# A change to a kernel

A Trainium2 kernel in Tile. Each change is traced through the code before it is run; then its result is given, and at the end why.

## The inputs

From the reference program:

~~~python
kernel_name = 'mk_conv_preact_d2_conv_nchw384_34fe19'
~~~

The reference program's inputs, by name, type and shape:

~~~text
x: float32 [8, 384, 64, 64]
L0_conv_norm_g: float32 [384]
L0_conv_norm_b: float32 [384]
L0_conv_qkv_w: float32 [384, 1152]
L0_conv_qkv_b: float32 [1152]
L0_conv_proj_w: float32 [384, 384]
L0_conv_proj_b: float32 [384]
L0_conv_rpb1: float32 [225, 4]
L0_conv_rpb2: float32 [225, 4]
L1_conv_fft_filter: float32 [384, 8, 5]
L1_conv_w_in: float32 [384, 384]
L1_conv_w_dw: float32 [384, 1, 3, 3]
L1_conv_w_out: float32 [384, 192]
~~~

## The kernel

This version passes the check below.

~~~python
from contextlib import ExitStack
import concourse.bass as bass
import concourse.tile as tile
from concourse import mybir
from concourse._compat import with_exitstack
F32 = mybir.dt.float32
AF = mybir.ActivationFunctionType
ALU = mybir.AluOpType
AX = mybir.AxisListType
P = 128
KC = 3
C = 384
WS = 8
SW = 64
ST = WS * SW
NS = SW // WS
HD = 48
SCALE = HD**-0.5
LN_EPS = 1e-5
GN_EPS = 1e-5
C_ID, C_ONES, C_GRP, C_FWD, C_INV, C_MASK = 0, 128, 256, 384, 512, 640
C_PICK = C_MASK + 3 * 64
N_CONST = C_PICK + 2
WAITS = 6.42, -38
FETCHES = {"qk_tile": 12, "v_tile": 24, "project": 12, "scores": 128, "apply": 128, "turn": 16,
           "ln_sums": 32, "mix": 12, "transform": 32, "back": 192, "finish": 48, "input_mean": 4,
           "input_std": 4, "second_mean": 4, "second_std": 4, "filter_weights": 4, "out_bias": 36,
           "qk_weights": 48, "spread_first": 16, "v_weights": 60}
RUN_AT = 208, 138
@with_exitstack
def block_kernel(ctx: ExitStack, tc: tile.TileContext, out, x, consts, fsel, wqk, wv, bqk, bv,
                 wp, bp, lng, lnb, rpb1, rpb2, w_in, w_dw, w_out, filt):
    nc = tc.nc
    B = x.shape[0]
    cp = ctx.enter_context(tc.tile_pool(name="const", bufs=1))
    sb = ctx.enter_context(tc.tile_pool(name="sb", bufs=1))
    small = ctx.enter_context(tc.tile_pool(name="small", bufs=4))
    ps = ctx.enter_context(tc.tile_pool(name="ps", bufs=4, space=bass.MemoryType.PSUM))
    dr = ctx.enter_context(tc.tile_pool(name="dr", bufs=2, space=bass.MemoryType.DRAM))
    def psum(name):
        return ps.tile([P, ST], F32, tag="gemm", name=name)
    def psum2(name):
        return ps.tile([P, 2, ST], F32, tag="att", bufs=2, name=name)
    fetched = {"count": 0, "empty": 0, "share": 0}
    def matmul(*args, **kw):
        tc.keep_in_program_order(nc.tensor.matmul(*args, **kw))
        fetched["count"] += 4
        n = min(fetched["empty"], fetched["share"])
        for _ in range(n):
            tc.keep_in_program_order(nc.tensor.nop(hint="empty"))
        fetched["empty"] -= n
        fetched["count"] += n
    def transpose(*args, **kw):
        tc.keep_in_program_order(nc.tensor.transpose(*args, **kw))
        fetched["count"] += 2
    def strip(tag, bufs, name):
        return sb.tile([P, KC, ST], F32, tag=tag, bufs=bufs, name=name)
    def row512(tag, bufs, name):
        return sb.tile([P, ST], F32, tag=tag, bufs=bufs, name=name)
    def rows_of(img, s):
        return img[:, s * WS:(s + 1) * WS, :].rearrange("(p k) h w -> p k (h w)", k=KC)
    cst = cp.tile([P, N_CONST], F32, name="cst")
    nc.sync.dma_start(out=cst, in_=consts)
    ln_sb = cp.tile([P, 2 * KC], F32, name="ln_sb")
    lng_sb, lnb_sb = ln_sb[:, 0:KC], ln_sb[:, KC:]
    nc.scalar.dma_start(out=lng_sb, in_=lng)
    nc.scalar.dma_start(out=lnb_sb, in_=lnb)
    ident = cst[:, C_ID:C_ID + P]
    ones_c = cst[:, C_ONES:C_ONES + P]
    grp = cst[:, C_GRP:C_GRP + P]
    fwd = cst[:, C_FWD:C_FWD + P]
    inv = cst[:, C_INV:C_INV + P]
    pick = cst[:, C_PICK:C_PICK + 2]
    eps_t = cp.tile([P, 1], F32, name="eps_t")
    nc.vector.memset(eps_t, LN_EPS)
    exp_t = cp.tile([P, 1], F32, name="exp_t")
    std_t = cp.tile([P, 1], F32, name="std_t")
    nc.scalar.activation(std_t, eps_t, AF.Sqrt)
    wqk_sb = cp.tile([P, KC, 6, P], F32, name="wqk_sb")
    raw_qk = []
    for t in range(2):
        raw = strip("oT", 2, f"wqk_raw{t}")
        nc.sync.dma_start(out=raw.rearrange("p k (j c) -> p k j c", c=P), in_=wqk[:, :, 4 * t:4 * t + 4, :])
        raw_qk.append(raw.rearrange("p k (b i c) -> p k b i c", b=2, c=P))
    wv_sb = cp.tile([P, KC, C], F32, name="wv_sb")
    wp_sb = cp.tile([P, KC, C], F32, name="wp_sb")
    wi_sb = cp.tile([P, KC, C], F32, name="wi_sb")
    first_x = []
    for s in range(NS):
        tag, bufs = ("x", 5) if s < 5 else (("xn", 1), ("ow", 1), ("y2", 1))[s - 5]
        t = strip(tag, bufs, f"x_first{s}")
        for k in (slice(0, KC),) if s < NS - 1 else (slice(0, 1), slice(1, 2), slice(2, 3)):
            nc.sync.dma_start(out=t[:, k], in_=rows_of(x[0], s)[:, k])
        first_x.append(t)
        if s == 1:
            nc.sync.dma_start(out=wv_sb, in_=wv)
    for dst, src in ((wp_sb, wp), (wi_sb, w_in)):
        nc.sync.dma_start(out=dst, in_=src)
    wo_sb = cp.tile([P, 2, C], F32, name="wo_sb")
    nc.sync.dma_start(out=wo_sb[:, 0, :], in_=w_out[0:P])
    for rows in (slice(0, 64), slice(64, P)):
        nc.sync.dma_start(out=wo_sb[rows, 1, :], in_=w_out[P:P + 64])
    blocks = []
    for j, t, hp, c in ((0, 0, 0, 0), (1, 1, 0, 32), (2, 0, 1, 64)):
        blocks += [(j, 0, 48, t, hp, 0), (j, 48, 16, t, hp, 96), (j, 64, 32, t, hp, 64)]
        blocks += [(1, 96, 16, 1, 1, 32), (1, 112, 16, 1, 1, 96)] if j == 1 else [(j, 96, 32, 1, 1, c)]
    by_branch = wqk_sb.rearrange("p k (b j) c -> p k b j c", b=2)
    in_order = tc.keep_in_program_order
    def pack_qk(br):
        for j, to, n, t, hp, of in blocks:
            nc.scalar.copy(by_branch[:, :, br, j, to:to + n], raw_qk[t][:, :, br, hp, of:of + n])
    bqk_sb = cp.tile([P, 6], F32, name="bqk_sb")
    vec = cp.tile([P, 2 * KC], F32, name="vec")
    bv_sb, bp_sb = vec[:, 0:KC], vec[:, KC:]
    for j, to, n, t, hp, of in blocks:
        nc.gpsimd.dma_start(out=bqk_sb[to:to + n].rearrange("p (b j) -> p b j", b=2)[:, :, j],
                            in_=bqk[of:of + n, 4 * t:4 * t + 4].rearrange("p (b i) -> p b i", b=2)[:, :, hp])
    nc.gpsimd.dma_start(out=bv_sb, in_=bv)
    nc.gpsimd.dma_start(out=bp_sb, in_=bp)
    dw_sb = cp.tile([P, KC, 9], F32, name="dw_sb")
    fsel_sb = cp.tile([40, P], F32, name="fsel_sb")
    filt_sb = sb.tile([40, C], F32, tag="t1", bufs=4, name="filt_sb")
    feff = cp.tile([P, C // 2], F32, name="feff")
    def filter_weights():
        pf = psum("pf")
        matmul(pf[:, 0:C], fsel_sb, filt_sb, start=True, stop=True)
        for h in range(2):
            nc.vector.tensor_copy(feff[h * 64:(h + 1) * 64], pf[h * 64:(h + 1) * 64, h * 192:(h + 1) * 192])
    bias_t, raw_bias = {}, []
    for br, tab in ((0, rpb1), (1, rpb2)):
        raw = sb.tile([P, 2, 64], F32, tag="t2", bufs=3, name=f"rpb_raw{br}")
        raw_bias.append(raw)
        for h in range(4):
            half = slice(h % 2 * 64, h % 2 * 64 + 64)
            for y2 in range(WS):
                nc.gpsimd.dma_start(
                    out=raw[half, h // 2, y2 * WS:(y2 + 1) * WS],
                    in_=bass.AP(tab.tensor, h * 225 + y2 * 15, [[15, 8], [1, 8], [1, 8]]),
                )
    for dst, src in ((fsel_sb, fsel), (filt_sb, filt), (dw_sb, w_dw)):
        nc.gpsimd.dma_start(out=dst, in_=src)
    def position_bias(br):
        t = cp.tile([P, 2, 64], F32, name=f"bias{br}")
        for hp in range(2):
            r = raw_bias[br][:, hp, :]
            rev = bass.AP(r.tensor, r.offset + 63, [list(r.ap[0]), [-1, 64]])
            tc.keep_in_program_order(nc.vector.tensor_copy(t[:, hp, :], rev))
        bias_t[br, 0, 0] = t
        t = bias_t[br, 0, 1] = cp.tile([P, 2, 64], F32, name=f"bias{br}_odd")
        for half in range(2):
            nc.vector.tensor_copy(t[64 - half * 64:P - half * 64], bias_t[br, 0, 0][half * 64:half * 64 + 64])
        for kind, odd in ((1, 0), (1, 1), (2, 1), (3, 1)) if br else ():
            t = cp.tile([P, 2, 64], F32, name=f"bias1_{kind}_{odd}")
            m = cst[:, C_MASK + (kind - 1) * 64:C_MASK + kind * 64]
            nc.vector.tensor_tensor(t, bias_t[1, 0, odd], m.unsqueeze(1).to_broadcast([P, 2, 64]), ALU.add)
            bias_t[1, kind, odd] = t
    bq_sb = cp.tile([P, 2, 6], F32, name="bq_sb")
    means, biases = {}, {}
    def all_biases():
        if not biases:
            biases["all"] = psum("pb")
        return biases["all"]
    def centre(w, *key):
        for k in range(KC):
            nc.scalar.activation(w[:, k], w[:, k], AF.Copy, scale=lng_sb[:, k:k + 1])
        pc = psum("pc")
        for k in range(KC):
            matmul(pc[:, 0:C], ones_c, w[:, k], start=(k == 0), stop=(k == KC - 1))
        means[key] = w, pc
    def take_off(*key):
        w, pc = means.pop(key)
        in_order(nc.vector.tensor_tensor(w, w, pc[:, 0:C].unsqueeze(1).to_broadcast([P, KC, C]), ALU.subtract))
    def qk_weights(br):
        pb = all_biases()[:, 3 * br:3 * br + 3]
        for j in range(3):
            for k in range(KC):
                matmul(pb[:, j:j + 1], wqk_sb[:, k, 3 * br + j, :], lnb_sb[:, k:k + 1],
                       start=(k == 0), stop=(k == KC - 1))
        centre(wqk_sb[:, :, 3 * br:3 * br + 3].rearrange("p k j c -> p k (j c)"), "qk", br)
    def qk_bias(br):
        own = bqk_sb[:, 3 * br:3 * br + 3]
        in_order(nc.vector.tensor_tensor(own, own, biases["all"][:, 3 * br:3 * br + 3], ALU.add))
        for i in range(2):
            in_order(nc.vector.tensor_scalar(bq_sb[:, i, 3 * br:3 * br + 3], own, pick[:, i:i + 1], None,
                                             ALU.mult))
    def v_weights():
        pv = biases["all"][:, 6:9]
        for lo, hi, kt, cols in ((0, P, 0, 0), (0, 64, 1, 192), (64, P, 1, 128), (0, P, 2, 256)):
            for k in range(KC):
                matmul(pv[lo:hi, kt:kt + 1], wv_sb[:, k, cols:cols + hi - lo], lnb_sb[:, k:k + 1],
                       start=(k == 0), stop=(k == KC - 1))
        centre(wv_sb, "v")
    def v_bias():
        in_order(nc.vector.tensor_tensor(bv_sb, bv_sb, biases["all"][:, 6:9], ALU.add))
    def out_bias():
        pp = psum("pp")
        for m in range(KC):
            for kt in range(KC):
                matmul(pp[:, m:m + 1], wp_sb[:, kt, m * P:(m + 1) * P], bv_sb[:, kt:kt + 1],
                       start=(kt == 0), stop=(kt == KC - 1))
        nc.vector.tensor_tensor(bp_sb, bp_sb, pp[:, 0:3], ALU.add)
    def strip_stats(st, s, t, first=False):
        for k in range(KC):
            i = nc.vector.bn_stats(st[:, s * KC + k, :], t[:, k, :])
            if first:
                tc.keep_in_program_order(i)
    def group_mean(st, name):
        mv = small.tile([P, 2], F32, tag="mv", name=f"mv_{name}")
        nc.vector.bn_aggr(mv, st)
        res = small.tile([P, 2], F32, tag="gs", name=f"gs_{name}")
        pm = psum(f"pm_{name}")
        matmul(pm[:, 0:1], grp, mv[:, 0:1], start=True, stop=True)
        nc.vector.tensor_copy(res[:, 0:1], pm[:, 0:1])
        tmp = small.tile([P, 2], F32, tag="gt", name=f"gt_{name}")
        nc.vector.tensor_tensor(tmp[:, 0:1], mv[:, 0:1], res[:, 0:1], ALU.subtract)
        nc.vector.tensor_tensor(tmp[:, 0:1], tmp[:, 0:1], tmp[:, 0:1], ALU.mult)
        nc.vector.tensor_tensor(tmp[:, 1:2], tmp[:, 0:1], mv[:, 1:2], ALU.add)
        return res, tmp
    def group_std(res, tmp, name):
        pv_ = psum(f"pv_{name}")
        matmul(pv_[:, 0:1], grp, tmp[:, 1:2], start=True, stop=True)
        sd = small.tile([P, 1], F32, tag="sd", name=f"sd_{name}")
        nc.scalar.activation(sd, pv_[:, 0:1], AF.Sqrt, bias=eps_t)
        nc.vector.reciprocal(res[:, 1:2], sd)
    def image_order(t):
        return t.rearrange("p (r w c) -> p w r c", r=WS, w=NS)
    def by_window(t):
        return t.rearrange("p (w r c) -> p w r c", w=NS, r=WS)
    plan = []
    def at(place, piece, *args):
        plan.append((place, len(plan), piece, args))
    xs, ys, y2s, qks, vs, os_, ots, x1s, zs = ({} for _ in range(9))
    z_bufs = [cp.tile([P, WS + 2, SW + 2], F32, name=f"z{i}") for i in range(7)]
    zs["count"] = 0
    for z in z_bufs:
        nc.gpsimd.memset(z[:, :, 0:1], 0.0)
        nc.gpsimd.memset(z[:, :, SW + 1:SW + 2], 0.0)
    v_bufs = [cp.tile([P, 16 * HD + 16], F32, name=f"v{i}") for i in range(2)]
    for v in v_bufs:
        nc.gpsimd.memset(v[:, 16 * HD:], 0.0)
    gs0, gs1, st0s, st1s, x1d = ({} for _ in range(5))
    def behind(i, other, kind, reason):
        tc.add_manual_dep(i.ins, other.ins.name, mybir.DependencyInfo(kind, mybir.DependencyReason.DATA),
                          reason=reason)
    def after_softmax(i):
        if "soft" in zs:
            behind(i, zs["soft"], mybir.DependencyClass.NoSync, "softmax first")
    def in_dense_work(i):
        if zs.get("gate"):
            behind(i, zs["gate"], mybir.DependencyClass.Sync, "transfer in dense work")
    def small_tiles(unit):
        pass
    def load(b, s, what):
        if b == 0 and (what == "stats" or what == "norm" and s < 3):
            xs[b, s, what] = first_x[s]
            return
        t = xs[b, s, what] = strip("x", 5, f"x_{what}_{b}_{s}")
        src = x1d[b][s] if what in ("mix", "finish") else rows_of(x[b], s)
        in_dense_work(nc.sync.dma_start(out=t, in_=src))
    def input_stats(b, s):
        if s == 0:
            st0s[b] = small.tile([P, NS * KC, 6], F32, tag="st0", bufs=1, name=f"st0_{b}")
        strip_stats(st0s[b], s, xs.pop((b, s, "stats")), b == 0)
    def input_mean(b):
        gs0[b], gs0[b, "var"] = group_mean(st0s[b], f"a{b}")
    def input_std(b):
        group_std(gs0[b], gs0[b, "var"], f"a{b}")
    def group_normal(b, s):
        t, gs = xs.pop((b, s, "norm")), gs0[b]
        y = ys[b, s] = strip("y", 3, f"y_{b}_{s}")
        for k in range(KC):
            nc.vector.tensor_scalar(by_window(y[:, k, :]), image_order(t[:, k, :]), gs[:, 0:1], gs[:, 1:2],
                                    ALU.subtract, ALU.mult)
        if summed(b, s):
            total = ys[b, s, "sum"] = t[:, 0, :]
            nc.vector.tensor_tensor(total, y[:, 0, :], y[:, 1, :], ALU.add)
            nc.vector.tensor_tensor(total, total, y[:, 2, :], ALU.add)
    def summed(b, s):
        return b > 0 or s > 2
    def ln_square(b, s):
        sq = ys[b, s, "sq"] = strip("sq", 1, f"sq_{b}_{s}")
        for k in (slice(0, KC),) if b + s else (slice(0, 1), slice(1, 2), slice(2, 3)):
            i = nc.scalar.activation(sq[:, k], ys[b, s][:, k], AF.Square)
            if b == 0 and s in (1, 2):
                behind(i, zs["first"], mybir.DependencyClass.NoSync, "the strip before first")
            after_out(i)
        for k in (1, 2) if summed(b, s) else ():
            nc.gpsimd.tensor_tensor(sq[:, 0, :], sq[:, 0, :], sq[:, k, :], ALU.add)
    def ln_sums(b, s):
        p = psum(f"ln_{b}_{s}")
        sq = ys.pop((b, s, "sq"))
        for to, t in ((0, ys[b, s]), (P, sq)):
            parts = [t[:, k, :] for k in range(KC)]
            if summed(b, s):
                parts = [sq[:, 0, :] if to else ys.pop((b, s, "sum"))]
            for k, part in enumerate(parts):
                for j in range(4):
                    matmul(p[32 * j:32 * (j + 1), to:to + P], ones_c[:, 0:32], part[:, j * P:(j + 1) * P],
                           start=(k == 0), stop=(k == len(parts) - 1))
        ys[b, s, "ln"] = p
    def ln_row(b, s):
        p = ys.pop((b, s, "ln"))
        m = sb.tile([P, 2 * P], F32, tag="lc", bufs=1, name=f"m_{b}_{s}")
        nc.scalar.copy(m, p[:, 0:2 * P])
        rc = sb.tile([P, P], F32, tag="lr", bufs=1, name=f"lr_{b}_{s}")
        i = nc.vector.tensor_tensor(rc, m[:, 0:P], m[:, 0:P], ALU.mult)
        if b == 0 and s < 2:
            in_order(i)
        nc.vector.tensor_tensor(rc, m[:, P:2 * P], rc, ALU.subtract)
        i = nc.scalar.activation(rc, rc, AF.Sqrt, bias=eps_t)
        if b + s:
            behind(nc.scalar.activation(exp_t, eps_t, AF.Exp), i, mybir.DependencyClass.NoSync, "table in time")
        nc.vector.reciprocal(rc, rc)
        if b == 0 and s < 2:
            zs["first"] = i
        if (b, s) == (0, 0):
            ys[b, s, "rc"] = rc
            return
        line = dr.tile([4, P], F32, tag="line", bufs=4, name=f"line_{b}_{s}")
        queue = nc.scalar if b == 0 and s < 2 else nc.sync
        queue.dma_start(out=line, in_=rc[0:P:32, :])
        rs = ys[b, s, "rs"] = row512("rs", 2, f"rs_{b}_{s}")
        queue.dma_start(out=rs, in_=bass.AP(line.tensor, line.offset, [[0, P], [1, ST]]))
    def spread_first():
        rs, rc = psum("rs_first"), ys.pop((0, 0, "rc"))
        for j in range(4):
            matmul(rs[:, j * P:(j + 1) * P], ident[:, 32 * j:32 * j + 1].to_broadcast([P, P]), rc,
                   start=True, stop=True)
        ys[0, 0, "rs"] = rs
    def ln_scale(b, s):
        y, rs = ys[b, s], ys.pop((b, s, "rs"))
        for k in (slice(0, KC),) if b + s else (slice(0, 1), slice(1, 2), slice(2, 3)):
            n = k.stop - k.start
            i = nc.vector.tensor_tensor(y[:, k], y[:, k], rs.unsqueeze(1).to_broadcast([P, n, ST]), ALU.mult)
            (after_softmax if b + s else in_order)(i)
    def shifted_half(b, s, half):
        if s < NS - 1:
            if half == 0:
                y2s[b, s] = strip("y2", 1, f"y2_{b}_{s}")
        elif half == 1:
            y2s[b, s] = strip("yw", 1, f"yw_{b}")
        dst = y2s[b, s].rearrange("p k (w r c) -> p k w r c", w=NS, r=WS)[:, :, :, 4 * half:4 * half + 4]
        y = ys[b, (s + half) % NS]
        src = y.rearrange("p k (w r c) -> p k w r c", w=NS, r=WS)[:, :, :, 4 - 4 * half:8 - 4 * half]
        nc.gpsimd.tensor_copy(dst[:, :, :, :, 0:4], src[:, :, :, :, 4:8])
        nc.gpsimd.tensor_copy(dst[:, :, 0:7, :, 4:8], src[:, :, 1:8, :, 0:4])
        nc.gpsimd.tensor_copy(dst[:, :, 7, :, 4:8], src[:, :, 0, :, 0:4])
    def qk_tile(b, s, br, t):
        y = y2s[b, s] if br else ys[b, s]
        nm = f"{b}_{s}_{br}"
        j = br * 3 + t
        pq = psum(f"pq_{nm}_{t}")
        for k in range(KC):
            matmul(pq, wqk_sb[:, k, j, :], y[:, k, :], start=(k == 0), stop=(k == KC - 1))
        def move(dst, to, of, n, bias, scale=1.0):
            return nc.scalar.activation(dst[to:to + n], pq[of:of + n], AF.Identity, bias=bias[of:of + n],
                                        scale=scale)
        if t == 0:
            for which in ("qab", "kab", "qcd", "kcd"):
                qks[b, s, br, which] = row512("qk", 5, f"{which}_{nm}")
        kcd, own = qks[b, s, br, "kcd"], bqk_sb[:, j:j + 1]
        if t == 1:
            d = qks[b, s, br, "kab"]
            move(d, 0, 0, 96, own)
            move(d, 96, 32, 32, own)
        else:
            d = qks[b, s, br, "qcd" if t else "qab"]
            move(d, 0, 0, 96, bq_sb[:, 0, j:j + 1], pick[0:96, 0:1])
            i = move(d, 96, 32, 32, bq_sb[:, 1, j:j + 1], pick[32:64, 1:2])
            if t == 0:
                zs["gate"] = i
        for to in ((0,), (32, 96), (64,))[t]:
            move(kcd, to, 96, 32, own)
    def v_tile(b, s, br, g):
        y = y2s[b, s] if br else ys[b, s]
        if g == 0:
            vs[b, s, br] = v_bufs[br]
        v = vs[b, s, br]
        pvv = psum(f"pvv_{b}_{s}_{br}_{g}")
        for i in range(2):
            pair = 2 * g + i
            for k in range(KC):
                matmul(pvv[:, i * 192:(i + 1) * 192], y[:, k, pair * P:(pair + 1) * P],
                                 wv_sb[:, k, br * 192:(br + 1) * 192], start=(k == 0), stop=(k == KC - 1))
        nc.scalar.copy(v[:, 384 * g:384 * (g + 1)], pvv[:, 0:384])
    def scores(b, s, br):
        pS = psum2(f"pS_{b}_{s}_{br}")
        for hp in range(2):
            q, k = (qks.pop((b, s, br, t + ("ab", "cd")[hp])) for t in "qk")
            for w in range(NS):
                tok = slice(w * 64, (w + 1) * 64)
                to = (hp * 4 + w // 2) * 64
                for par in range(2):
                    rows, half = slice(par * 64, (par + 1) * 64), (par + w) % 2
                    matmul(pS[half * 64:(half + 1) * 64, w % 2, to:to + 64], q[rows, tok], k[rows, tok],
                           start=True, stop=True)
        qks[b, s, br, "S"] = pS
    def weights(b, s, br):
        nm = f"{b}_{s}_{br}"
        pS = qks.pop((b, s, br, "S")).rearrange("p o (h w j) -> p o h w j", h=2, j=64)
        e = sb.tile([P, 2 * NS, 64], F32, tag="e", bufs=1, name=f"e_{nm}")
        e5 = e.rearrange("p (h w o) j -> p o h w j", h=2, o=2)
        row = 1 if (br == 1 and s == NS - 1) else 0
        spans = ((0, 0, 4, row),) + (((1, 0, 3, row), (1, 3, 4, 2 + row)) if br == 1 else ((1, 0, 4, row),))
        for odd, a, z, kind in spans:
            nc.vector.tensor_tensor(
                e5[:, odd, :, a:z, :], pS[:, odd, :, a:z, :],
                bias_t[br, kind, odd].unsqueeze(2).to_broadcast([P, 2, z - a, 64]), ALU.add)
        mx = small.tile([P, 2 * NS], F32, tag="mx", bufs=2, name=f"mx_{nm}")
        i = nc.vector.tensor_reduce(mx, e, AX.X, ALU.max)
        if br == 0 and "added" in zs:
            behind(i, zs.pop("added"), mybir.DependencyClass.NoSync, "residual first")
        zs["soft"] = nc.vector.tensor_tensor(e, e, mx.unsqueeze(2).to_broadcast([P, 2 * NS, 64]), ALU.subtract)
        qks[b, s, br, "e"] = e
    def exponent(b, s, br):
        e = qks[b, s, br, "e"]
        nc.scalar.activation(e, e, AF.Exp)
    def divide(b, s, br):
        e = qks[b, s, br, "e"]
        rc = small.tile([P, 2 * NS], F32, tag="rc", bufs=2, name=f"rc_{b}_{s}_{br}")
        nc.vector.tensor_reduce(rc, e, AX.X, ALU.add)
        nc.vector.reciprocal(rc, rc)
        zs["soft"] = nc.vector.tensor_tensor(e, e, rc.unsqueeze(2).to_broadcast([P, 2 * NS, 64]), ALU.mult)
    def turn(b, s, br):
        nm = f"{b}_{s}_{br}"
        e = qks.pop((b, s, br, "e"))
        pT = psum2(f"pT_{nm}")
        for i in range(NS):
            transpose(pT[:, i // 4, i % 4 * P:(i % 4 + 1) * P], e[:, 2 * i:2 * i + 2, :], ident)
        eT = sb.tile([P, 2, ST], F32, tag="eT", bufs=1, name=f"eT_{nm}")
        nc.scalar.copy(eT, pT)
        qks[b, s, br, "eT"] = eT
    def apply(b, s, br):
        eT, v = qks.pop((b, s, br, "eT")), vs.pop((b, s, br))
        pA = psum2(f"pA_{b}_{s}_{br}")
        for hp in range(2):
            for pair in range(4):
                to = (hp * 4 + pair) * 64
                for par, q in ((0, 0), (1, 1), (0, 1), (1, 0)):
                    rows, of = slice(q * 64, (q + 1) * 64), (pair * 4 + hp * 2 + par) * HD
                    col = pair * P + (par + q) % 2 * 64
                    matmul(pA[par * 64:(par + 1) * 64, q, to:to + 64], v[rows, of:of + 64],
                           eT[rows, hp, col:col + 64], start=True, stop=True)
        qks[b, s, br, "A"] = pA
    def out_tile(b, s):
        if (b, s) not in ots:
            tag, bufs = ("oT", 2) if s else ("ow", 1)
            ots[b, s] = sb.tile([P, KC, WS, SW], F32, tag=tag, bufs=bufs, name=f"oT_{b}_{s}")
        return ots[b, s]
    def after_out(i):
        if "out" in zs:
            behind(i, zs["out"], mybir.DependencyClass.NoSync, "weighted values first")
    def put(b, s, br):
        pA = qks.pop((b, s, br, "A")).rearrange("p o (h w r c) -> p o h w r c", h=2, w=4, r=WS)
        o = sb.tile([P, 2, ST], F32, tag="o", bufs=1, name=f"o_{b}_{s}_{br}")
        def columns(first, n, step=16, c=WS):
            return bass.AP(o.tensor, o.offset + first, [list(o.ap[0]), [ST, 2], [step, n], [SW, WS], [1, c]])
        if br == 0:
            for q in range(2):
                nc.scalar.copy(columns(q * WS, 4), pA[:, q])
            parts = ((slice(0, WS), 0, out_tile(b, s)),)
        else:
            nc.scalar.copy(columns(4, 4), pA[:, 0])
            nc.scalar.copy(columns(12, 3), pA[:, 1, :, 0:3])
            nc.scalar.copy(columns(60, 1, c=4), pA[:, 1, :, 3:4, :, 0:4])
            zs["out"] = nc.scalar.copy(columns(0, 1, c=4), pA[:, 1, :, 3:4, :, 4:8])
            parts = ((slice(4, 8), 0, out_tile(b, s)), (slice(0, 4), 256, out_tile(b, (s + 1) % NS)))
        edge = (P, 64)[br]
        for rows, of, oT in parts:
            n = (rows.stop - rows.start) * SW
            for h in range(4):
                row = h % 2 * 64 - h * HD
                for a, z in ((h * HD, min((h + 1) * HD, edge)), (max(h * HD, edge), (h + 1) * HD)):
                    if a < z:
                        to = a + br * P + (64 if a >= edge else 0)
                        nc.gpsimd.dma_start(out=oT[to % P:to % P + z - a, to // P, rows],
                                            in_=o[row + a:row + z, h // 2, of:of + n])
    def project(b, s, m):
        oT, t = ots[b, s], xs[b, s, "add"]
        pr = psum(f"pr_{b}_{s}_{m}")
        for kt in range(KC):
            matmul(pr, wp_sb[:, kt, m * P:(m + 1) * P], oT[:, kt].rearrange("p r c -> p (r c)"),
                             start=(kt == 0), stop=(kt == KC - 1))
        after_softmax(nc.vector.scalar_tensor_tensor(t[:, m, :], pr, bp_sb[:, m:m + 1], t[:, m, :],
                                                     ALU.add, ALU.add))
    def keep(b, s):
        if b not in x1d:
            x1d[b] = dr.tile([NS, P, KC, ST], F32, tag="x1d", name=f"x1d_{b}")
            st1s[b] = small.tile([P, NS * KC, 6], F32, tag="st1", bufs=2, name=f"st1_{b}")
        strip_stats(st1s[b], s, xs[b, s, "add"])
    def store(b, s):
        in_dense_work(nc.sync.dma_start(out=x1d[b][s], in_=xs.pop((b, s, "add"))))
    def second_mean(b):
        gs1[b] = group_mean(st1s.pop(b), f"b{b}")
    def second_std(b):
        gs, var = gs1[b]
        group_std(gs, var, f"b{b}")
        shift = small.tile([P, 1], F32, tag="sh", bufs=2, name=f"sh_{b}")
        nc.vector.scalar_tensor_tensor(shift, gs[:, 0:1], -1.0, gs[:, 1:2], ALU.mult, ALU.mult)
        gs1[b] = gs[:, 1:2], shift
    def normal_x1(b, s):
        t, (gain, shift) = xs.pop((b, s, "mix")), gs1[b]
        xn = x1s[b, s] = strip("xn", 1, f"xn_{b}_{s}")
        for k in range(KC):
            nc.scalar.activation(by_window(xn[:, k, :]), image_order(t[:, k, :]), AF.Identity,
                                 bias=shift, scale=gain)
    def mix(b, s, i):
        pt = psum(f"pt_{b}_{s}_{i}")
        for k in range(KC):
            matmul(pt[:, 0:C], x1s[b, s][:, k, i * P:(i + 1) * P], wi_sb[:, k, :],
                             start=(k == 0), stop=(k == KC - 1))
        t1 = sb.tile([P, C], F32, tag="t1", bufs=4, name=f"t1_{b}_{s}_{i}")
        nc.scalar.copy(t1, pt[:, 0:C])
        zs[b, s, "t1", i] = t1
    def transform(b, s, j):
        pf_ = [psum(f"pf_{b}_{s}_{j}_{p}") for p in range(2)]
        t2 = zs[b, s, "t2", j] = sb.tile([P, 2, 2, C // 2], F32, tag="t2", bufs=3, name=f"t2_{b}_{s}_{j}")
        for i in range(2):
            t1 = zs.pop((b, s, "t1", 2 * j + i))
            for h in range(2):
                for p in ((0, 1), (1, 0))[h]:
                    rows, cols = slice(p * 64, (p + 1) * 64), slice(h * 64, (h + 1) * 64)
                    matmul(pf_[p][cols, i * 192:(i + 1) * 192], fwd[rows, rows],
                           t1[rows, h * 192:(h + 1) * 192], start=True, stop=True)
        for p in range(2):
            nc.vector.tensor_tensor(t2[:, p], pf_[p][:, 0:C].rearrange("p (i c) -> p i c", i=2),
                                    feff.unsqueeze(1).to_broadcast([P, 2, C // 2]), ALU.mult)
    def back(b, s):
        t2 = [zs.pop((b, s, "t2", j)) for j in range(2)]
        pz = [psum(f"pz_{b}_{s}_{m}") for m in (0, 2, 1)]
        pz = {0: pz[0], 2: pz[1], 1: pz[2]}
        for parts in (((0, 0, 0, 0), (2, 1, 1, 128), (0, 1, 0, 64), (2, 0, 1, 64)),
                      ((1, 0, 0, 128), (1, 1, 1, 0))):
            for i in range(4):
                for p in range(2):
                    for m, half, h, c in parts:
                        rows = slice(h * 64, (h + 1) * 64)
                        matmul(pz[m][half * 64:(half + 1) * 64, (2 * i + p) * 64:(2 * i + p + 1) * 64],
                               t2[i // 2][rows, p, i % 2, c:c + 64], inv[rows, rows], start=True, stop=True)
        zs[b, s, "pz"] = pz
        for m in (0, 2):
            inner(b, s, m)
    def inner(b, s, m):
        z = z_bufs[zs["count"] % len(z_bufs)]
        zs["count"] += 1
        if s == 0:
            nc.gpsimd.memset(z[:, 0, 1:SW + 1], 0.0)
        if s == NS - 1:
            nc.gpsimd.memset(z[:, WS + 1, 1:SW + 1], 0.0)
        nc.scalar.activation(z[:, 1:9, 1:SW + 1].rearrange("p r (w c) -> p w r c", c=WS),
                             by_window(zs[b, s, "pz"][m]), AF.Copy)
        zs[b, s, m] = z
    def borders(b, s):
        inner(b, s, 1)
        for m in (0, 2, 1) if s else ():
            above, z = zs[b, s - 1, m], zs[b, s, m]
            after_out(nc.scalar.copy(above[:, WS + 1, 1:SW + 1], z[:, 1, 1:SW + 1]))
            after_out(nc.scalar.copy(z[:, 0, 1:SW + 1], above[:, WS, 1:SW + 1]))
    TAPS = (4, 0, 1, 2, 3, 5, 6, 7, 8)
    on_pe = {(B - 1, s): {1: 5} for s in range(NS - 1)}
    on_pe[B - 2, NS - 1] = {1: 5}
    on_pe[B - 1, NS - 1] = {2: 5, 1: 9}
    def tap_matrices():
        d = strip("y", 3, "taps").rearrange("p k (t c) -> p (k t) c", c=P)
        d2 = strip("y", 3, "taps2").rearrange("p k (t c) -> p (k t) c", c=P)
        for m, n, to in ((1, 9, d), (2, 5, d2)):
            for i in range(n):
                nc.scalar.activation(to[:, i], ident, AF.Copy, scale=dw_sb[:, m, TAPS[i]:TAPS[i] + 1])
        zs["taps"] = {1: d[:, 0:9], 2: d2}
    def conv_taps(b, s):
        pc = psum2(f"pc_{b}_{s}")
        for i, (m, n) in enumerate(on_pe[b, s].items()):
            zs[b, s, "zz", m] = pc[:, i]
            for j in range(n):
                dy, dx = TAPS[j] // 3, TAPS[j] % 3
                matmul(pc[:, i], zs["taps"][m][:, j], zs[b, s, m][:, dy:dy + 8, dx:dx + SW],
                       start=(j == 0), stop=(j == n - 1))
    def conv(b, s, m, tap):
        z = zs[b, s, m]
        n = on_pe.get((b, s), {}).get(m, 0)
        if tap < max(n, 1):
            return
        if tap == max(n, 1):
            zz = row512("zz", 5, f"zz_{b}_{s}_{m}")
            if n == 0:
                after_out(nc.scalar.activation(zz.rearrange("p (r c) -> p r c", c=SW), z[:, 1:9, 1:SW + 1],
                                               AF.Copy, scale=dw_sb[:, m, 4:5]))
                zs[b, s, "zz", m] = zz
            zs[b, s, "acc", m] = zz
        acc, old = zs[b, s, "acc", m], zs[b, s, "zz", m]
        dy, dx = TAPS[tap] // 3, TAPS[tap] % 3
        i = nc.vector.scalar_tensor_tensor(acc.rearrange("p (r c) -> p r c", c=SW),
                                           z[:, dy:dy + 8, dx:dx + SW], dw_sb[:, m, TAPS[tap]:TAPS[tap] + 1],
                                           old.rearrange("p (r c) -> p r c", c=SW), ALU.mult, ALU.add)
        if b < B - 1 and m and tap == 1:
            tc.keep_in_program_order(i)
        if b < B - 1:
            after_softmax(i)
        zs[b, s, "zz", m] = acc
    def gate(b, s):
        zz = {m: zs[b, s, "zz", m] for m in range(KC)}
        g1 = row512("g1", 2, f"g1_{b}_{s}")
        nc.scalar.activation(zz[0], zz[0], AF.Gelu)
        nc.scalar.activation(g1[64:P], zz[2][0:64], AF.Gelu)
        nc.vector.tensor_tensor(g1[0:64], g1[64:P], zz[2][64:P], ALU.mult)
        nc.vector.tensor_tensor(g1[64:P], g1[64:P], zz[2][64:P], ALU.mult)
        nc.vector.tensor_tensor(zz[0], zz[0], zz[1], ALU.mult)
        zs[b, s, "g"] = zz[0], g1
    def finish(b, s):
        g0, g1 = zs[b, s, "g"]
        t = xs[b, s, "finish"]
        pw = [psum(f"pw_{b}_{s}_{m}") for m in range(2)]
        pw2 = psum2(f"pw2_{b}_{s}")
        full, lo, hi = slice(0, ST), slice(0, 256), slice(256, ST)
        pw = [(pw[0], 0, full), (pw[1], 1, full), (pw2[:, 0, lo], 2, lo), (pw2[:, 1, lo], 2, hi)]
        for i, half, r in ((0, 0, 0), (1, 1, 1), (0, 1, 0), (1, 0, 1), (2, 0, 0), (3, 1, 1), (2, 1, 0), (3, 0, 1)):
            p, m, tok = pw[i]
            rows, cols = slice(r * 64, (r + 1) * 64), slice(half * 64, (half + 1) * 64)
            matmul(p[cols], wo_sb[rows, 1, m * P + half * 64:m * P + half * 64 + 64], g1[rows, tok],
                   start=True, stop=False)
        for p, m, tok in pw:
            matmul(p, wo_sb[:, 0, m * P:(m + 1) * P], g0[:, tok], start=False, stop=True)
        for m in range(2):
            nc.vector.tensor_tensor(t[:, m, :], pw[m][0], t[:, m, :], ALU.add)
        by_half = t[:, 2, :].rearrange("p (o n) -> p o n", o=2)
        zs["added"] = nc.vector.tensor_tensor(by_half, pw2[:, :, lo], by_half, ALU.add)
        nc.sync.dma_start(out=rows_of(out[b], s), in_=t)
    for b in range(B):
        first = 2 * NS * b
        for s in range(NS):
            u = first - 14.84 + s if b else -10 + 0.1 * s
            at(u, load, b, s, "stats")
            at(u + (0.5 if b else 0.05), input_stats, b, s)
        if b == 0:
            at(-9.99, pack_qk, 0)
            at(-9.98, qk_weights, 0)
            at(-9.97, v_weights)
            at(-9.96, pack_qk, 1)
            at(-9.95, qk_weights, 1)
            for place, key in ((-9.82, ("qk", 0)), (-9.62, ("v",)), (-9.42, ("qk", 1))):
                at(place, take_off, *key)
            at(-9.26, qk_bias, 0)
            at(-9.26, v_bias)
            at(-9.26, qk_bias, 1)
            at(-2.7, spread_first)
            at(-0.6, position_bias, 0)
            at(-0.4, position_bias, 1)
            at(0.2, out_bias)
            at(0.2, filter_weights)
        at(first - 5.8 if b else -8, input_mean, b)
        at(first - 5.4 if b else -7.9, input_std, b)
        for s in range(NS):
            u = first + 2 * s
            v = u - 4
            early = 1.75 if b == 0 and s == 1 else 0
            at(v - 0.84 - early, load, b, s, "norm")
            at(v + 0.15 - early, group_normal, b, s)
            at(v + 0.45 - (1.35 if early else 0), ln_square, b, s)
            if b:
                at(v + 0.985, small_tiles, v + 1)
            at(v + 0.99 - early, ln_sums, b, s)
            at(v + 0.99 if (b, s) != (0, 1) else -2.6, ln_row, b, s)
            at(v + 1.35, ln_scale, b, s)
            if s:
                at(v + 1.50, shifted_half, b, s - 1, 1)
            else:
                at(u - 1.15, shifted_half, b, NS - 1, 1)
            at(u - 1.2 if s < NS - 1 else v + 1.55, shifted_half, b, s, 0)
            for br in range(2):
                w = u + br
                for t in range(3):
                    at(w - 1 + (0.14, 0.34, 0.55)[t], qk_tile, b, s, br, t)
                for g in range(2):
                    at(w - 1 + ((0.78, 0.86), (0.67, 0.88))[br][g], v_tile, b, s, br, g)
                at(w + 0.05, scores, b, s, br)
                at(w + 0.12, weights, b, s, br)
                at(w + 0.13, exponent, b, s, br)
                at(w + (0.23, 0.26)[br], divide, b, s, br)
                at(w + 0.80, turn, b, s, br)
                at(w + 1.00, apply, b, s, br)
                at(w + 1.07, put, b, s, br)
            if 0 < s < NS - 1:
                places = [u + 3 + f for f in (0.27, 0.45, 0.70)]
            else:
                places = [first + 2 * NS + f + (0.0 if s else 0.24) for f in (0.36, 0.44, 0.52)]
            at(int(places[0]) - 0.84, load, b, s, "add")
            for m in range(KC):
                at(places[m], project, b, s, m)
            at(places[2] + 0.1, keep, b, s)
            at(int(places[2]) + 1.15, store, b, s)
        first += 2 * NS
        at(first + 1.25, second_mean, b)
        at(first + (1.90 if b < B - 1 else 1.995), second_std, b)
        if b == B - 1:
            at(first + 2, tap_matrices)
        for s in range(NS):
            u = first + 2 + 2 * s
            at(u - 0.84, load, b, s, "mix")
            at(u + 0.02, normal_x1, b, s)
            for i in range(4):
                at(u + (0.28, 0.45, 0.60, 0.78)[i], mix, b, s, i)
            for j in range(2):
                at(u + (0.995, 1.02)[j], transform, b, s, j)
            if b < B - 1:
                at(u + 1.985, small_tiles, u + 2)
            at(u + 1.99, back, b, s)
            at(u + 2.08 if b < B - 1 or s < NS - 1 else u + 1.991, borders, b, s)
            for n, m in enumerate((0, 2, 1)):
                for tap in range(1, 6):
                    at(u + (2.62, 3.10, 3.5)[n] + 0.05 * tap + (0.4 if n == 2 and tap > 3 else 0), conv, b, s, m, tap)
                for tap in range(6, 9):
                    at(u + 4.2 + 0.25 * (n * 3 + tap - 6) / 9, conv, b, s, m, tap)
            if (b, s) in on_pe:
                at(u + 2.3, conv_taps, b, s)
            at(u + 5.16, load, b, s, "finish")
            at(u + 4.5, gate, b, s)
            at(u + 6.10, finish, b, s)
    order = [p[2:] for p in sorted(plan, key=lambda p: p[:2])]
    count, dense, empty = fetched["count"], [], [0] * len(order)
    for i, (piece, args) in enumerate(order):
        count += 4 * sum(on_pe[args].values()) if piece is conv_taps else FETCHES.get(piece.__name__, 0)
        if piece in (qk_tile, project):
            dense.append(i)
        elif piece is scores:
            dense = []
        elif piece is ln_sums and not summed(*args):
            count += 64
        elif piece is small_tiles:
            n = (RUN_AT[args[0] % 2] - count - round(WAITS[0] * args[0] + WAITS[1])) % 256
            if n < 132:
                count += n
                for j in range(n):
                    empty[dense[j % len(dense)]] += 1
    for (piece, args), n in zip(order, empty):
        fetched["empty"], fetched["share"] = n, (n + 2) // 3
        piece(*args)
    assert fetched["count"] == count
def _constants():
    import numpy as np
    c = np.zeros((P, N_CONST), np.float32)
    c[:, C_ID:C_ID + P] = np.eye(P)
    c[:, C_ONES:C_ONES + P] = 1.0 / C
    c[:, C_GRP:C_GRP + P] = np.kron(np.eye(P // 4), np.full((4, 4), 0.25))
    q = np.array([1, 1, 1, 0, 1, 1, 0]).repeat(16)
    c[0:112, C_PICK] = SCALE * q
    c[48:64, C_PICK + 1] = SCALE
    yy, xx = np.meshgrid(np.arange(WS), np.arange(WS), indexing="ij")
    basis, sel = [], []
    def add(ky, kx, entries, both):
        ph = 2 * np.pi * (ky * yy + kx * xx) / WS
        for f in (np.cos, np.sin) if both else (np.cos,):
            basis.append(f(ph).ravel() * (np.sqrt(2.0) if both else 1.0) / WS)
            col = np.zeros(40)
            for (a, b), w in entries:
                col[a * 5 + b] += w
            sel.append(col)
    for kx in (0, 4):
        for ky in (0, 4):
            add(ky, kx, [((ky, kx), 1.0)], False)
        for ky in (1, 2, 3):
            add(ky, kx, [((ky, kx), 0.5), ((8 - ky, kx), 0.5)], True)
    for kx in (1, 2, 3):
        for ky in range(8):
            add(ky, kx, [((ky, kx), 1.0)], True)
    basis = np.array(basis)
    c[:, C_FWD:C_FWD + P] = np.kron(np.eye(2), basis.T)
    c[:, C_INV:C_INV + P] = np.kron(np.eye(2), basis)
    fsel = np.tile(np.array(sel).T, (1, 2)).astype(np.float32)
    low, right = (yy.ravel() >= 4), (xx.ravel() >= 4)
    for kind, region in ((1, low * 1), (2, right * 1), (3, low * 2 + right)):
        m = np.where(region[:, None] != region[None, :], -100.0, 0.0)
        c[:, C_MASK + (kind - 1) * 64:C_MASK + kind * 64] = np.concatenate([m, m])
    return c, fsel
def _layout(i):
    import numpy as np
    a = {k: np.asarray(v) for k, v in i.items()}
    qkv_w, qkv_b = a["L0_conv_qkv_w"], a["L0_conv_qkv_b"]
    wqk = np.zeros((C, 16, 64), np.float32)
    wqk[:, :, :HD] = qkv_w[:, :2 * C].reshape(C, 16, HD)
    bqk = np.zeros((16, 64), np.float32)
    bqk[:, :HD] = qkv_b[:2 * C].reshape(16, HD)
    row = np.r_[0:128, 192:256, 128:192, 256:384]
    col = np.arange(C).reshape(P, KC).T.ravel()
    hid = np.r_[0:128, 192:320, 128:192, 320:384]
    tiles = lambda v: v.reshape(KC, P, -1).transpose(1, 0, 2)
    return {
        "x": a["x"],
        "wqk": wqk.reshape(P, KC, 8, P),
        "wv": qkv_w[:, 2 * C:].reshape(P, KC, C),
        "bqk": bqk.reshape(8, P).T,
        "bv": qkv_b[2 * C:][row].reshape(KC, P).T,
        "wp": tiles(a["L0_conv_proj_w"][row][:, col]),
        "bp": a["L0_conv_proj_b"].reshape(P, KC),
        "lng": a["L0_conv_norm_g"].reshape(P, KC),
        "lnb": a["L0_conv_norm_b"].reshape(P, KC),
        "rpb1": a["L0_conv_rpb1"].T,
        "rpb2": a["L0_conv_rpb2"].T,
        "w_in": a["L1_conv_w_in"][hid].T.reshape(P, KC, C),
        "w_dw": tiles(a["L1_conv_w_dw"].reshape(C, 9)[hid]),
        "w_out": a["L1_conv_w_out"].T[:, col],
        "filt": a["L1_conv_fft_filter"].reshape(C, 40)[hid].T,
    }
_ARGS = ["x", "consts", "fsel", "wqk", "wv", "bqk", "bv", "wp", "bp", "lng", "lnb", "rpb1", "rpb2",
         "w_in", "w_dw", "w_out", "filt"]
def kernel(**inputs):
    import numpy as _np
    import concourse.bacc as _bacc
    import concourse.tile as _tile
    from concourse import mybir as _mybir
    from concourse.bass_utils import run_bass_kernel_spmd as _run
    laid = _layout(inputs)
    laid["consts"], laid["fsel"] = _constants()
    nc = _bacc.Bacc("TRN2", target_bir_lowering=False, num_devices=1)
    arrays, args = {}, []
    for name in _ARGS:
        a = _np.ascontiguousarray(laid[name])
        arrays[f"in_{name}_dram"] = a
        args.append(nc.dram_tensor(f"in_{name}_dram", a.shape, _mybir.dt.from_np(a.dtype), kind="ExternalInput").ap())
    out = nc.dram_tensor("out_0_dram", laid["x"].shape, F32, kind="ExternalOutput").ap()
    with _tile.TileContext(nc) as tc:
        block_kernel(tc, out, *args)
    r = _run(nc, [arrays], core_ids=[0])
    return r.results[0]["out_0_dram"]
~~~

## The check

Each version is built for the chip and then run in the instruction-level simulator with its race detector on. The run must end, and the outputs must be finite and agree with the reference within bounds. A version can fail by a data race, a semaphore race, a deadlock, NaN or inf, wrong values, a read of memory that it has not written, or a refusal by the build. The simulator fills memory that was never written with NaN and refuses most reads of bytes that still belong to an earlier tile. Tile gives a tile its slot at its first write; tiles of one tag take their slots in the order in which the code first writes them, while other ready work may be reordered; a deadlock over slots is found when the kernel is built.

## Change 1, to the kernel above

~~~diff
--- before.py
+++ after.py
@@ -73,8 +73,8 @@
     pick = cst[:, C_PICK:C_PICK + 2]
     eps_t = cp.tile([P, 1], F32, name="eps_t")
     nc.vector.memset(eps_t, LN_EPS)
-    exp_t = cp.tile([P, 1], F32, name="exp_t")
-    std_t = cp.tile([P, 1], F32, name="std_t")
+    table_t = cp.tile([P, 2], F32, name="table_t")
+    exp_t, std_t = table_t[:, 0:1], table_t[:, 1:2]
     nc.scalar.activation(std_t, eps_t, AF.Sqrt)
     wqk_sb = cp.tile([P, KC, 6, P], F32, name="wqk_sb")
     raw_qk = []
@@ -120,12 +120,14 @@
     dw_sb = cp.tile([P, KC, 9], F32, name="dw_sb")
     fsel_sb = cp.tile([40, P], F32, name="fsel_sb")
     filt_sb = sb.tile([40, C], F32, tag="t1", bufs=4, name="filt_sb")
-    feff = cp.tile([P, C // 2], F32, name="feff")
+    feff = cp.tile([P, 2, C // 2], F32, name="feff")
     def filter_weights():
         pf = psum("pf")
         matmul(pf[:, 0:C], fsel_sb, filt_sb, start=True, stop=True)
-        for h in range(2):
-            nc.vector.tensor_copy(feff[h * 64:(h + 1) * 64], pf[h * 64:(h + 1) * 64, h * 192:(h + 1) * 192])
+        for p in range(2):
+            for h in range(2):
+                rows = slice((h ^ p) * 64, (h ^ p) * 64 + 64)
+                nc.vector.tensor_copy(feff[rows, p], pf[rows, h * 192:(h + 1) * 192])
     bias_t, raw_bias = {}, []
     for br, tab in ((0, rpb1), (1, rpb2)):
         raw = sb.tile([P, 2, 64], F32, tag="t2", bufs=3, name=f"rpb_raw{br}")
@@ -486,7 +488,7 @@
     def keep(b, s):
         if b not in x1d:
             x1d[b] = dr.tile([NS, P, KC, ST], F32, tag="x1d", name=f"x1d_{b}")
-            st1s[b] = small.tile([P, NS * KC, 6], F32, tag="st1", bufs=2, name=f"st1_{b}")
+            st1s[b] = small.tile([P, NS * KC, 6], F32, tag="st1", bufs=1, name=f"st1_{b}")
         strip_stats(st1s[b], s, xs[b, s, "add"])
     def store(b, s):
         in_dense_work(nc.sync.dma_start(out=x1d[b][s], in_=xs.pop((b, s, "add"))))
@@ -519,24 +521,26 @@
             t1 = zs.pop((b, s, "t1", 2 * j + i))
             for h in range(2):
                 for p in ((0, 1), (1, 0))[h]:
-                    rows, cols = slice(p * 64, (p + 1) * 64), slice(h * 64, (h + 1) * 64)
+                    rows, cols = slice(p * 64, (p + 1) * 64), slice((h ^ p) * 64, (h ^ p) * 64 + 64)
                     matmul(pf_[p][cols, i * 192:(i + 1) * 192], fwd[rows, rows],
                            t1[rows, h * 192:(h + 1) * 192], start=True, stop=True)
         for p in range(2):
             nc.vector.tensor_tensor(t2[:, p], pf_[p][:, 0:C].rearrange("p (i c) -> p i c", i=2),
-                                    feff.unsqueeze(1).to_broadcast([P, 2, C // 2]), ALU.mult)
+                                    feff[:, p].unsqueeze(1).to_broadcast([P, 2, C // 2]), ALU.mult)
     def back(b, s):
         t2 = [zs.pop((b, s, "t2", j)) for j in range(2)]
         pz = [psum(f"pz_{b}_{s}_{m}") for m in (0, 2, 1)]
         pz = {0: pz[0], 2: pz[1], 1: pz[2]}
-        for parts in (((0, 0, 0, 0), (2, 1, 1, 128), (0, 1, 0, 64), (2, 0, 1, 64)),
-                      ((1, 0, 0, 128), (1, 1, 1, 0))):
-            for i in range(4):
-                for p in range(2):
-                    for m, half, h, c in parts:
-                        rows = slice(h * 64, (h + 1) * 64)
-                        matmul(pz[m][half * 64:(half + 1) * 64, (2 * i + p) * 64:(2 * i + p + 1) * 64],
-                               t2[i // 2][rows, p, i % 2, c:c + 64], inv[rows, rows], start=True, stop=True)
+        of = {(0, 0): (0, 0), (0, 1): (0, 64), (1, 0): (0, 128), (1, 1): (1, 0), (2, 0): (1, 64), (2, 1): (1, 128)}
+        turns = (((0, 0, 0), (0, 2, 1), (0, 0, 1), (0, 2, 0)),
+                 ((0, 1, 0), (1, 0, 1), (1, 1, 1), (1, 0, 0)),
+                 ((1, 2, 0), (0, 1, 1), (1, 2, 1), (1, 1, 0)))
+        for i in range(4):
+            for p, m, half in (job for turn in turns for job in turn):
+                h, c = of[m, half]
+                rows = slice((h ^ p) * 64, (h ^ p) * 64 + 64)
+                matmul(pz[m][half * 64:(half + 1) * 64, (2 * i + p) * 64:(2 * i + p + 1) * 64],
+                       t2[i // 2][rows, p, i % 2, c:c + 64], inv[rows, rows], start=True, stop=True)
         zs[b, s, "pz"] = pz
         for m in (0, 2):
             inner(b, s, m)
~~~

### Trace

1. The hunks in order.
- H1: `exp_t` and `std_t` become columns 0 and 1 of one tile `table_t`, shape [128, 2].
- H2: `feff` grows from [128, 192] to [128, 2, 192]; `filter_weights` makes four copies out of `pf`, with rows chosen by `h ^ p`.
- H3: tag `st1` goes from 2 slots to 1.
- H4: `transform` writes `pf_[p]` at partitions `(h ^ p) * 64`; the product reads `feff[:, p]`.
- H5: `back` issues its matmuls into `pz[0]`, `pz[2]`, `pz[1]` in a new order, with operand rows `(h ^ p) * 64`.

2. H1. `std_t` is written once by `nc.scalar.activation(std_t, eps_t, AF.Sqrt)` and `exp_t` by the `AF.Exp` call in `ln_row`. Both writes are on ScalarE, to disjoint columns. Column 1 starts at byte 4, aligned for fp32. No line reads either name, so no unwritten byte is read.

3. H2, coverage. (p, h) = (0,0) writes rows 0:64 of `feff[:, 0]` from columns 0:192. (0,1) writes rows 64:128 from 192:384. (1,0) writes rows 64:128 of `feff[:, 1]` from 0:192. (1,1) writes rows 0:64 from 192:384. Both planes are fully written, and every read lies in `pf[:, 0:C]`, which the matmul writes on 128 partitions.

4. H2, values. Is row r + 64 of `pf` equal to row r? `fsel = np.tile(np.array(sel).T, (1, 2))` repeats the 64 frequency columns, so it is. Thus `feff[rows(h ^ p), p]` holds the filter of channel half h for all 64 frequencies.

5. Space. `feff` adds 768 bytes per partition. `st1` is 24 × 6 × 4 = 576 bytes per slot and loses one slot. `table_t` replaces two tiles with one. The net growth is at most 192 bytes, less one small padded tile. The kernel is large, and its total is not formed here. This stays a small open risk.

6. H3. Can one slot of `st1` deadlock? With F = 16b, `keep(b, s)` stands at `places[2] + 0.1`. For s = 1 that is F + 2 + 3.70 + 0.1 = F + 5.8, the first write of `st1s[b]`. For s = 6 it is F + 15.8. For s = 7 it is F + 16.62 and for s = 0 it is F + 16.86. The only read is `bn_aggr` in `second_mean(b)` at F + 17.25. The next image first writes at F + 16 + 5.8 = F + 21.8, after that read. The read depends on nothing of tile b + 1, so the slot is free in time. All 24 rows are written by the eight `keep` calls before the read.

7. H4, placement. The issue order for each i is (h,p) = (0,0), (0,1), (1,1), (1,0). Row tiles are p: 0, 1, 1, 0. Banks are `pf_[p]`. Output halves h ^ p are 0, 1, 0, 1. Each `pf_[p]` gets both halves for both i, so columns 0:384 are written on 128 partitions. Bank `pf_[0]` is written only from rows 0:64 and `pf_[1]` only from rows 64:128, so no bank sees two row tiles. Each matmul has `start=True, stop=True` and nothing accumulates, so cleared bits do no harm. `t2[rows(h ^ p), p]` is window p, channel half h, multiplied by the matching filter from step 4.

8. H5, count and values. The twelve jobs (p, m, half) cover p = 0: (0,0), (2,1), (0,1), (2,0), (1,0), (1,1); and p = 1: (0,1), (1,1), (0,0), (2,0), (2,1), (1,0). Each pair appears once. 12 × 4 = 48 matmuls × 4 = 192, equal to `"back": 192`, so the final assert holds. The map `of` equals the old `parts`: (0,0)→(0,0), (2,1)→(1,128), (0,1)→(0,64), (2,0)→(1,64), (1,0)→(0,128), (1,1)→(1,0). Rows h ^ p match step 7. `inv` is `np.kron(np.eye(2), basis)`, so both diagonal blocks are equal. Both operands start at the same partition. The values are unchanged.

9. H5, row tiles against banks. The Trainium skill, "PSUM — Partial Sum Buffer", states that different row tiles may not access one bank at the same time, and that two such writes into one bank and quadrant raise a collision. Tile gives two TensorE instructions queue order only. In the old code each (m, half) had one h, so each bank half was written from a single row tile throughout.

10. The new sequence for one i, as bank / output half / row tile r = h ^ p:
- 1: m0 / 0 / r0. 2: m2 / 1 / r1. 3: m0 / 1 / r0. 4: m2 / 0 / r1.
- 5: m1 / 0 / r0. 6: m0 / 1 / r1. 7: m1 / 1 / r0. 8: m0 / 0 / r1.
- 9: m2 / 0 / r0. 10: m1 / 1 / r1. 11: m2 / 1 / r0. 12: m1 / 0 / r1.
Every bank half is now written from both row tiles: m0 half 0 by jobs 1 and 8, m0 half 1 by 3 and 6, m2 half 0 by 4 and 9, m2 half 1 by 2 and 11, m1 half 0 by 5 and 12, m1 half 1 by 7 and 10.

11. Can such a pair be in flight together? The closest pairs are 3 and 6, 7 and 10, and across trips 11 and the next 2, each three apart. No semaphore lies between them. The Trainium skill, "TensorE: Matmul & The Clock Gate", says matmuls start and end in program order, but those on different tiles overlap with starts about 4 ns apart.

12. What separates them is the reuse of an array tile (r, half). Job 3 uses (r0, half 1) and job 6 uses (r1, half 1). Job 5 reuses (r0, half 0) of job 1, and job 6 reuses the tile of job 2. Job 6 therefore follows job 2 on its own tile, and job 3 is not on that tile. Job 3 starts just after job 2 and ends just after it, so job 6 can start while job 3 is still writing `pz[0]` partitions 64:128. Jobs 4 and 5 share a row tile or a column half with it, but not both: job 4 is (r1, half 0), job 5 is (r0, half 0). None of jobs 4, 5, 6 waits on the tile of job 3; its first reuse is job 7.

13. The same holds for 7 (r0, half 1, `pz[1]`) and 10 (r1, half 1, `pz[1]`): jobs 8 and 9 sit on half 0, and the tile of job 7 is reused first by job 11. The pairs on half 0 are farther apart: between 1 and 8 stands job 5 on the tile of job 1, between 4 and 9 stands job 8, and between 5 and 12 stands job 9. Those close. The half 1 pairs have no such intervening job.

14. Does the passing code hold an equal pattern? In `finish`, `pw[0]` half 0 gets r0 and half 1 gets r0 only. `pw2[:, 0]` and `pw2[:, 1]` each get one row tile in that loop. `scores` writes bank 0, half 0 from rows 0 and bank 0, half 1 from rows 1, different quadrants. The pattern of step 12 is new, so the passing run gives it no cover.

15. Weighing. Values, coverage, counts and the `st1` slot all close. Space is a small open risk at build. The first fault met is in the first `back`, i = 0: jobs 3 and 6 write `pz[0]` partitions 64:128 from different row tiles with nothing ordering them. The turns look built around groups of four, and a detector that treats such groups as serial would pass them; the printed lines show no wait that makes it so. The forecast is a PSUM bank conflict.

Verdict before the run: it fails with a data race (chance of passing: 40 in 100).

### Result

The version failed with a data race.

~~~text
PsumBankConflict: PSUM bank conflict (core 0): PE WRITE(pz_0_0_0_4356) and the earlier PE WRITE(pz_0_0_0_4356) both use PSUM bank 2, partitions 64-95, and nothing orders them: the earlier instruction is PE instruction #2155 and engine PE is only synchronized with PE instructions through #2138. PSUM collision: two Tensor Engine matmuls from different row tiles (stationary operands at SBUF partitions 0 and 64, tiling mode 64x64) write the same PSUM bank quadrant (partitions 64-127 and 64-127) without ordering. The PE array runs different row tiles of one tiling mode concurrently; on trn2 this is NRT error 1004 (PSUM_COLLISION) at 4 or more fp32 columns per matmul and silently wrong sums at 1-2 columns.
Prior Instruction I-4361 :  PE Matmult out=[dt.float32@pz_0_0_0_4356_set+32768:[[512, 64], [1, 64]]] in=[dt.float32@cst_69_set+512:[[834, 64], [1, 64]], dt.float32@t2_0_0_0_4056_set+64:[[768, 64], [1, 64]]] start_tensor_calc=True stop_tensor_calc=True tile_size=(64, 64) tile_position=(0, 64) 
Current Instruction I-4364 :  PE Matmult out=[dt.float32@pz_0_0_0_4356_set+32832:[[512, 64], [1, 64]]] in=[dt.float32@cst_69_set+53952:[[834, 64], [1, 64]], dt.float32@t2_0_0_0_4056_set+49600:[[768, 64], [1, 64]]] start_tensor_calc=True stop_tensor_calc=True tile_size=(64, 64) tile_position=(64, 64) 
~~~

## Trying a fix

Step 12 names this pair: I-4361 is job 3 (row tile 0) and I-4364 job 6 (row tile 64), both writing partitions 64-127 of `pz_0_0_0`. Each quadrant needs one row tile; step 10's mixing affects all three tiles, so banks must follow `h ^ p`.

~~~diff
--- before.py
+++ after.py
@@ -530,6 +530,7 @@
     def back(b, s):
         t2 = [zs.pop((b, s, "t2", j)) for j in range(2)]
-        pz = [psum(f"pz_{b}_{s}_{m}") for m in (0, 2, 1)]
-        pz = {0: pz[0], 2: pz[1], 1: pz[2]}
+        pr = [psum(f"pz_{b}_{s}_r{r}") for r in range(2)]
+        pz1 = psum2(f"pz_{b}_{s}_1")
+        pz = {0: (pr[0], pr[1]), 2: (pr[1], pr[0]), 1: (pz1[:, 0], pz1[:, 1])}
         of = {(0, 0): (0, 0), (0, 1): (0, 64), (1, 0): (0, 128), (1, 1): (1, 0), (2, 0): (1, 64), (2, 1): (1, 128)}
         turns = (((0, 0, 0), (0, 2, 1), (0, 0, 1), (0, 2, 0)),
@@ -540,5 +541,5 @@
                 h, c = of[m, half]
                 rows = slice((h ^ p) * 64, (h ^ p) * 64 + 64)
-                matmul(pz[m][half * 64:(half + 1) * 64, (2 * i + p) * 64:(2 * i + p + 1) * 64],
+                matmul(pz[m][p][half * 64:(half + 1) * 64, (2 * i + p) * 64:(2 * i + p + 1) * 64],
                        t2[i // 2][rows, p, i % 2, c:c + 64], inv[rows, rows], start=True, stop=True)
         zs[b, s, "pz"] = pz
@@ -552,6 +553,8 @@
         if s == NS - 1:
             nc.gpsimd.memset(z[:, WS + 1, 1:SW + 1], 0.0)
-        nc.scalar.activation(z[:, 1:9, 1:SW + 1].rearrange("p r (w c) -> p w r c", c=WS),
-                             by_window(zs[b, s, "pz"][m]), AF.Copy)
+        for p in range(2):
+            nc.scalar.activation(z[:, 1:9, 1:SW + 1].rearrange("p r (w o c) -> p o w r c", o=2, c=WS)[:, p],
+                                 zs[b, s, "pz"][m][p].rearrange("p (w o r c) -> p o w r c", o=2, r=WS, c=WS)[:, p],
+                                 AF.Copy)
         zs[b, s, m] = z
     def borders(b, s):
~~~

Tiles 0 and 2 share two banks, one per row tile; tile 1 takes two banks by window parity. Each bank quadrant then has one row tile, and no columns overlap. Matmul counts stay. The new risk is an `att` slot held until `borders`; `scores` may wait for `put` or `borders`, but neither needs that later `scores`. The parity views could be refused. Both risks look smaller than the fault that is closed. Chance of passing: 80 in 100.

The patched version passed the check.

The pass bears out that keeping each bank quadrant to one row tile removes the reported fault, though it was not run on a chip. Tiles 0 and 2 choose their bank by row tile; tile 1 chooses it by window parity, which is not `h ^ p`. The swapped halves and `turns` stay. The patch needs two evacuations per tile where one served before, and it holds an `att` slot until `borders`. The planes of `pz1` still mix row tiles across quadrants. "banks must follow `h ^ p`" is too strong: a wait between the writes is another way.

## Why change 1 failed

The rule comes from the message and the Trainium skill, "PSUM — Partial Sum Buffer": unsynchronized TensorE writes from different row tiles of one tiling mode into one bank and quadrant collide. Before the change, one `h` per `(m, half)` kept each quadrant on one row tile.

The AWS sentence quoted on that page forbids the whole bank. The passing `pz1` planes use different quadrants; the simulator pass does not settle that case for the chip.

The trace in hindsight. Steps 10 to 12 decided it, naming jobs 3 and 6, the pair reported.

False, step 12: "Jobs 4 and 5 share a row tile or a column half with it". Job 4 (r1, half 0) shares neither with job 3 (r0, half 1).

False, step 13: "The half 1 pairs have no such intervening job". Between jobs 2 and 11, job 6 reuses job 2's tile.

Steps 12 and 13 guessed that reusing an array tile separates writes, and "Those close" in step 13 rests on that guess alone; the message speaks only of synchronization. The half 0 pairs likely conflict too (not run). The build succeeded, settling space and the `st1` slot. Jobs 3 and 6 lie in consecutive groups of four, so the detector does not treat such groups as serial.

To carry over. When a change alters which SBUF partitions the operands of tiled matmuls start at, changes where in PSUM they write, or reorders them, list the row tile for every PSUM bank and quadrant written. Two row tiles of one tiling mode on one bank and quadrant need a wait or an explicit drain between them, or separate banks (the check also accepts separate quadrants of one bank); disjoint columns and queue order do not separate them.
